# A change to a kernel

A Trainium2 kernel in raw Bass. Each change is traced through the code before it is run; then its result is given, and at the end why.

## The inputs

From the reference program:

~~~python
kernel_name = 'mk_prb_d2_jaxref_r8_4517a7'
~~~

The reference program's inputs, by name, type and shape:

~~~text
L0_attn_h: float32 [16, 256, 128]
L0_attn_Wqvk: float32 [128, 384]
L0_attn_Wo: float32 [128, 128]
L0_ffn_router_w: float32 [8, 128]
L0_ffn_router_b: float32 [8]
L0_ffn_W: float32 [8, 128, 256]
L0_ffn_V: float32 [8, 128, 256]
L0_ffn_W_out: float32 [8, 256, 128]
L1_attn_Wq: float32 [8, 16, 16]
L1_attn_Wk: float32 [8, 16, 16]
L1_attn_Wv: float32 [8, 16, 16]
L1_attn_W1: float32 [128, 128]
L1_attn_W2: float32 [128, 128]
L1_attn_gn_w: float32 [128]
L1_attn_gn_b: float32 [128]
L1_ffn_Wr: float32 [128, 8]
L1_ffn_br: float32 [8]
L1_ffn_W1: float32 [8, 128, 512]
L1_ffn_b1: float32 [8, 512]
L1_ffn_W2: float32 [8, 512, 128]
L1_ffn_b2: float32 [8, 128]
~~~

## The kernel

This version passes the check below. Parts that the changes do not touch are left out, as marked.

~~~python
from contextlib import ExitStack
import concourse.bass as bass
from concourse import mybir
F32 = mybir.dt.float32
F32R = mybir.dt.float32r
BF16 = mybir.dt.bfloat16
U32 = mybir.dt.uint32
ALU = mybir.AluOpType
ACT = mybir.ActivationFunctionType
AX = mybir.AxisListType
ds = bass.ds
P = 128
B, S, D = 16, 256, 128
N = B * S
NT = N // P
TB = S // P
EPS = 1e-5
H0, HD0 = 16, 8
H1, HD1 = 8, 16
E = 8
# ... lines 21 to 26 stand in the diff
NEG = -1e30
GH = 4
G0 = B * H0 // GH
G1 = B * H1 // GH
MIDDLE = 4
GPB0 = H0 // GH
RING = 8
PAIRS = RING // 2
# ... lines 35 to 37 left out
NB = N // BLK
TPB = BLK // P
# ... lines 40 to 43 left out
def build(nc, a, out):
    ctx = ExitStack()
    with ctx:
        def sb(name, shape, dt=F32, where=ctx):
            return where.enter_context(nc.sbuf_tensor(name, shape, dt))
        def sem(name):
            return ctx.enter_context(nc.semaphore(name))
        def dram(name, shape, dt=F32):
            return nc.dram_tensor(name, shape, dt, kind="Internal").ap()
        qk_parts = dram("qk_parts", [B, 2, 3, P, S], BF16)
# ... lines 54 to 62 stand in the diff
        before = sb("before", [P, P], BF16)
        ones_h = sb("ones_h", [P, P], BF16)
        moments = sb("moments", [P, NT, 2])
# ... lines 66 to 77 left out
        rank_e = sb("rank_e", [P, 2, E])
        eps = sb("eps", [P, 1])
        warm = sb("warm", [P, 1])
        rb1_s = sb("rb1_s", [P, H1])
# ... lines 82 to 88 stand in the diff
        w_k = sb("w_k", [P, P], where=era)
# ... lines 90 to 96 stand in the diff
        r_a = sb("r_a", [P, 2, NT, E], where=era)
        r_b = sb("r_b", [P, 2, NT, E], where=era)
        r_s = sb("r_s", [P, 8, 2, NT], where=era)
        rank = sb("rank", [P, NT, E], where=era)
# ... lines 101 to 111 stand in the diff
        wv_tok = sb("wv_tok", [P, 2, TB, D], where=era)
        wvn = sb("wvn", [P, 2, S], where=era)
        rden = sb("rden", [P, 2, TB, GH], where=era)
# ... lines 115 to 119 left out
        with ExitStack() as part:
            tables = sb("tables", [P, 3, P], where=part)
            stats = sb("stats", [P, 4, TB, 6], where=part)
            mom0 = sb("mom0", [P, 4, TB, 2], where=part)
            xn_ring = sb("xn_ring", [P, 4, TB, D], where=part)
# ... lines 125 to 127 left out
        with ExitStack() as part:
            stats1 = sb("stats1", [P, NT, 6], where=part)
            o_ring = sb("o_ring", [P, 2, S], where=part)
            probs = sb("probs", [P, 2, 3, 512], where=part)
        era.close()
        era = ExitStack()
        x_hl = sb("x_hl", [P, 2, N], where=era)
        w1_h = sb("w1_h", [P, E, FH1], where=era)
        w1_l = sb("w1_l", [P, E, FH1], where=era)
        w_raw = sb("w_raw", [P, 2, FH1], where=era)
        w1_first = sb("w1_first", [P, FH1], where=era)
        gT = sb("gT", [P, 2 * P], where=era)
        with ExitStack() as part:
            logits1 = sb("logits1", [P, NT, E], where=part)
            gam = sb("gam", [P, 2, S], where=part)
            v1 = sb("v1", [P, NT, H1, HD1], where=part)
            sg = sb("sg", [P, NT, D], where=part)
# ... lines 145 to 149 left out
            order = sb("order", [P, NT, E, E], where=part)
# ... lines 151 to 175 left out
        ps = ctx.enter_context(nc.psum_tensor("ps", [P, 8, 512], F32))
        x_in = [sem(f"x_in{c}") for c in range(len(ARRIVE) - 1)]
        w_in, late_in, experts_in = sem("w_in"), sem("late_in"), sem("experts_in")
        zeroed = sem("zeroed")
# ... lines 180 to 187 left out
        kept = [sem(f"kept{v}") for v in range(4)]
# ... lines 189 to 203 left out
        out_done = sem("out_done")
        scattered, expert_rows, xgt_mm, xgt_put = (sem(n) for n in ("scattered", "expert_rows", "xgt_mm", "xgt_put"))
# ... lines 206 to 211 stand in the diff
        p1_mm = sem("p1_mm")
        qk1_mm, qk1_scaled, qk1_hi, qk1_res, qk1_mid, qk1_lo = (
# ... lines 214 to 232 left out
        def num(g): return g[0] * RING + g[1]
        def div(g, by): return g[0] * (RING // by) + g[1] // by
        def plus(g, k): return g[0], g[1] + k
        def at(g, size): return g[1] % size
        def known(g): return isinstance(g[0], int)
# ... lines 238 to 252 left out
        def past(g, n):
            return not known(g) or num(g) >= n
# ... lines 255 to 258 left out
        def within(g, total):
            return not known(g) or num(g) < total
        def wait_kept(eng, times):
            for v in range(4):
                eng.wait_ge(kept[v], times * 16 * B // 4)
# ... lines 264 to 292 left out
        EARLY, LATE = slice(0, NT * 3 // 4), slice(NT * 3 // 4, NT)
        TAIL0 = 4
        TAIL1 = 7
        SUMS = 5
        PARTS = 8
        GATES = G1 + 1
        def ps_t(u): return ps[:, 4 * u, 0:S]
        def ps_qk(u): return ps[:, 4 * u + 1, :]
        def ps_v(u): return ps[:, 4 * u + 3, 0:TB * (D + E)].rearrange("p (t c) -> p t c", t=TB)
        def ps_s(c): return ps[:, c, :]
        def ps_st(c): return ps[:, 3 + c, :]
        def ahead_of_all(g): return known(g) and num(g) == 1
        ps_o = ps[:, 6, 0:S]
        ps_tok = ps[:, 6, S:2 * S]
        ps_wv = ps[:, 7, P:P + S]
        ps_m = ps[0:2 * GH, 7, 0:P]
        def ps_count(n): return ps[:, 6 + n, S:2 * S]
        qk_rows = qk_parts.rearrange("b c i (d a h) t -> b c (i d) a (h t)", d=HD0, a=2)
        @block.sync
        def _(sp):
# ... lines 313 to 319 stand in the diff
            def keep_parts(b, v):
                sp.wait_ge(qk_lo, b + 1 + CREDIT)
                sp.dma_start(qk_parts[ds(b, 1)].rearrange("o c i p t -> p (o c i) t"), qk_p[:, v, :, :, :].rearrange("p c i t -> p (c i) t"))\
                  .then_inc(qk_stored[v], 16)
            def load_pair(b, half, r):
                rows = 3 * HD0
                src = qk_rows[ds(b, 1), 1, :, half].rearrange("o r c -> (o r) c")
                sp.dma_start(k_st[0:R0, r, :, :].rearrange("p h t -> p (h t)"), src.unsqueeze(1).broadcast_to([rows, 3, 2 * GH * S]))\
                  .then_inc(stack_in[r], 16)
                src = qk_rows[ds(b, 1), 0, :, half].rearrange("o (i d) c -> (o d) i c", d=HD0)
                for j in range(3):
# ... lines 331 to 337 stand in the diff
            def load_expert(which, e):
                w, name = expert_weights[which]
                sp.dma_start(w[:, ds(e, 1), :, :], a[name][:, ds(e, 1), :, :]).then_inc(experts_in, 16)
            def keep0(b, v):
# ... lines 342 to 348 stand in the diff
            for b in range(4):
                keep0(b, b)
# ... lines 351 to 360 left out
            def move_max(g):
                r = at(g, RING)
                sp.wait_ge(mneg_done, num(g) + 1)
                sp.dma_start(q_st[R0:R0 + 1, r // 2, (r % 2) * GH:(r % 2) * GH + GH, :]
                             .rearrange("o h (t q) -> o (h t) q", t=TB),
                             m_neg[:, r % 4, :]).then_inc(mrow_in[r % 4], 16)
# ... lines 367 to 375 stand in the diff
                    load_pair(div(far, GPB0), at(far, GPB0) // 2, at(far, RING) // 2)
            run_slots(sp, G0, slot, lambda: None, peel=2)
            sp.wait_ge(x1_done, 2)
            sp.dma_start(gam[:, :, :], a["gam"]).then_inc(late_in, 16)
# ... lines 380 to 389 left out
            def keep_x(b, v):
                sp.wait_ge(xl_put, b + 1 + CREDIT)
                sp.dma_start(x_hl[:, :, ds(b * S, S)], xr[:, v, :, :]).then_inc(kept[v], 16)
# ... lines 393 to 398 left out
            def load_queries(b, r, loaded):
                rows = 3 * HD1
# ... lines 401 to 404 left out
            def load_keys(b, r, loaded):
                rows = 3 * HD1
                for first, end, parts in ((0, 2, 3), (2, 3, 2)):
                    src = qk1_rows[ds(b, 1), 1, first * HD1:end * HD1].rearrange("o d c -> (o d) c")
                    n = (end - first) * HD1
                    sp.dma_start(k1_st[first * rows:first * rows + n * parts, ds(r, 1), :, :].rearrange("p o h t -> p (o h t)"),
                                 src.unsqueeze(1).broadcast_to([n, parts, H1 * S])).then_inc(loaded, 16)
# ... lines 412 to 457 left out
            def load_gate(j, e):
                sp.dma_start(gate_b[:, e, :], gate_rows[e:e + 1, ds(j * BLK, BLK)].broadcast_to([P, BLK])).then_inc(gate_in[e], 16)
# ... lines 460 to 482 left out
        def _(pool):
# ... lines 484 to 488 left out
            nc.gpsimd.memset(v_ring[:, :, :, :, :], 1.0).then_inc(zeroed, 1)
            nc.gpsimd.memset(ones_h[:, :], 1.0).then_inc(zeroed, 1)
# ... lines 491 to 502 stand in the diff
            run_sequences(pool, low0)
            def put_values(b, u):
# ... lines 505 to 511 left out
            def scatter(first, end):
                for t in range(first, min(end, NT)):
                    for c in range(2):
# ... lines 515 to 531 stand in the diff
            scatter(0, FIRST)
            for b in range(B - 1):
                if b + 2 < B:
                    pool.wait_ge(pv_done, (b + 1) * GPB0)
# ... lines 536 to 558 stand in the diff
                nc.gpsimd.tensor_tensor(qk1_p[:, v, :, 2, :], qk1_rest[:, u, :, :], qk1_p[:, v, :, 1, :], ALU.subtract).then_inc(qk1_lo, 1)
                pool.wait_ge(sg_put, b + 1)
                nc.gpsimd.tensor_tensor(sg[:, ds(b * TB, TB), :], sg[:, ds(b * TB, TB), :],
                                        gn_b[:, :].unsqueeze(1).broadcast_to([P, TB, D]), ALU.add).then_inc(sg_done, 1)
# ... lines 563 to 575 left out
            def step(b, u, e):
# ... lines 577 to 579 left out
                if more(b, -1) and (not isinstance(b, int) or b >= 1):
                    pool.wait_ge(z_a, b)
                    tiles = z[:, 1 - u % 2, :, :]
                    nc.gpsimd.tensor_tensor(tiles, tiles, gn_w[:, :].unsqueeze(1).broadcast_to([P, TB, D]), ALU.mult).then_inc(z_b, 1)
                    pool.wait_ge(z_b, b)
                    nc.gpsimd.tensor_tensor(tiles, tiles, sg[:, ds((b - 1) * TB, TB), :], ALU.add).then_inc(z_done, 1)
# ... lines 586 to 601 left out
            with pool.Fori(1, 3) as ii:
                for u in range(4):
                    step(ii * 4 + u, u, ii * 2 + u // 2)
                    tiles = ds((ii * 4 + (u - 4)) * (NT // PARTS), NT // PARTS)
                    nc.gpsimd.tensor_tensor(order[:, tiles, :, :], order[:, tiles, :, :],
                                            p1[:, tiles, :].unsqueeze(2).broadcast_to([P, NT // PARTS, E, E]), ALU.mult).then_inc(gates_done, 1)
# ... lines 608 to 611 left out
            def add_expert(j, e):
                pool.wait_ge(yv, j * E + e + 1)
                if e:
                    if e > 1:
                        pool.wait_ge(summed, j * (E - 1) + e - 1)
                    nc.gpsimd.tensor_tensor(acc[:, :], acc[:, :], yt[:, e % 2, :], ALU.add).then_inc(summed, 1)
# ... lines 618 to 627 left out
        def _(act):
            for dst, name in ((ident[:, :], "ident"), (w_q[:, :], "w_q"), (w_k[:, :], "w_k"), (w_vr[:, :], "w_vr"), (rb0[:, :], "rb0")):
                act.dma_start(dst, a[name]).then_inc(w_in, 16)
# ... lines 631 to 661 left out
            def negate_max(g):
                act.wait_ge(mtr_done, num(g) + 1)
                if past(g, 4):
                    act.wait_ge(mrow_in[at(g, 4)], div(g, 4) * 16)
                nc.scalar.activation(m_neg[:, at(g, 4), :], ps_m, ACT.Copy, scale=-1.0).then_inc(mneg_done, 1)
            def evacuate(g):
# ... lines 668 to 670 left out
                nc.scalar.activation(o_ring[:, at(g, 2), :], ps_o, ACT.Copy).then_inc(o_evac, 1)
# ... lines 672 to 680 left out
            def slot(g, late=False):
# ... lines 682 to 693 left out
                if known(g) and num(g) == 1:
                    act.wait_ge(pick_d, 1)
                    nc.scalar.activation(r_s[:, 1, 0, :], r_s[:, 0, 0, :], ACT.Exp).then_inc(pick_e, 1)
            def middle():
                for c in range(SLOTS // 512):
                    act.wait_ge(xgt_mm, c + 1)
                    nc.scalar.activation(xgT[:, c * 512:(c + 1) * 512], ps[:, c, :], ACT.Copy).then_inc(xgt_put, 1)
# ... lines 701 to 709 left out
            def put_down(e):
                act.wait_ge(down_mm, e + 1)
                nc.scalar.activation(y_sb[:, 2 * e:2 * e + 2, :].rearrange("p c d -> p (c d)"), ps[:, 4 + e % 2, 0:2 * D], ACT.Copy)\
                  .then_inc(y_put, 1)
            run_slots(act, G0, slot, middle, peel=2, tail=TAIL0)
            def deviation1(n, tiles):
                act.wait_ge(var_ready, B + n)
                nc.scalar.activation(std[:, tiles], var[:, tiles], ACT.Sqrt).then_inc(std_ready, 1)
# ... lines 718 to 727 left out
            def high_x(b, v):
                act.wait_ge(tr_done, B + b + 1)
                act.wait_ge(p1_mm, b + 1)
                act.wait_ge(kept[v], filled(b, v, 16) + 16 * B // 4)
# ... lines 732 to 762 left out
            def hidden_unit(j, m):
# ... lines 764 to 767 left out
                nc.scalar.activation(r32(f_h[:, m % 4, :]), ps[:, m % 4, :], ACT.Relu).then_inc(f_hi, 1)
            def put_heads(g):
# ... lines 770 to 774 left out
                if past(g, 8):
                    act.wait_ge(z_a, div(g, 2) - 3)
# ... lines 777 to 780 left out
                if past(g, 4):
                    act.wait_ge(ss_done, div(g, 2) - 1)
                nc.scalar.activation(sq[:, u, :, g[1] % 2 * GH * HD1:(g[1] % 2 + 1) * GH * HD1]
                                     .rearrange("p t (h d) -> p t h d", h=GH), heads, ACT.Square).then_inc(ret_put, 1)
            def evacuate1(g):
# ... lines 786 to 788 left out
                nc.scalar.activation(o1_ring[:, at(g, 2), :], ps_o1, ACT.Copy).then_inc(o1_evac, 1)
            act.wait_ge(lg1_put, B + CREDIT)
            def slot(g, late=False):
                u = at(g, 2)
                if known(g) and num(g) == 1:
                    for v in range(3):
                        act.wait_ge(kept[v], 2 * 16 * B // 4)
# ... lines 796 to 819 left out
                if known(g) and num(g) == GATES:
                    act.wait_ge(gt_mm, 1)
                    nc.scalar.activation(gT[:, :], ps_at1, ACT.Copy).then_inc(gt_put, 1)
# ... lines 823 to 842 left out
        def _(dve):
# ... lines 844 to 846 left out
            def variance_of(b, v):
# ... lines 848 to 850 left out
                nc.vector.tensor_scalar(var[:, v * TB:(v + 1) * TB], mom0[:, v, :, 1], EPS, None, ALU.add).then_inc(var_ready, 1)
# ... lines 852 to 854 left out
            def normalise0(b, v):
                dve.wait_ge(rstd_ready, b + 1)
                for t in range(TB):
                    nc.vector.tensor_scalar(xn_ring[:, v, t, :], x[:, ds(b * TB + t, 1), :].rearrange("p o c -> p (o c)"),
                                            mom0[:, v, t, 0:1], rstd[:, v * TB + t:v * TB + t + 1], ALU.subtract, ALU.mult).then_inc(xn_ready, 1)
# ... lines 860 to 864 left out
            def parts0(b, v):
# ... lines 866 to 868 left out
                nc.vector.tensor_tensor(logits0[:, ds(b * TB, TB), :], ps_v(v % 2)[:, :, D:D + E],
                                        rb0[:, :].unsqueeze(1).broadcast_to([P, TB, E]), ALU.add).then_inc(lg_put, 1)
# ... lines 871 to 874 left out
                if more(b, 3):
# ... lines 876 to 878 left out
                    if not isinstance(b, int) or b >= 1:
                        dve.wait_ge(tr_done, b)
                        dve.wait_ge(kept[(v + 3) % 4], filled(b + 3, (v + 3) % 4, 16))
                    normalise0(b + 3, (v + 3) % 4)
# ... lines 883 to 889 stand in the diff
            for first in (0, 2):
                dve.wait_ge(x_in[first // 2], 16)
                for b in (first, first + 1):
# ... lines 893 to 895 left out
                for b in range(first, min(first + 2, 3)):
# ... lines 897 to 902 left out
            def then(instruction):
                step[0] += 1
                instruction.then_inc(routed, 1)
                dve.wait_ge(routed, step[0])
            by_expert = [P, NT, E]
            dve.wait_ge(lg_put, B + CREDIT)
            def mark_best(c):
                left = r_b[:, 0, :, :] if c else logits0[:, :, :]
                if c:
                    then(nc.vector.scalar_tensor_tensor(out=left, in0=picked[:, 0, :, :], scalar=-3e38, in1=logits0[:, :, :],
                                                        op0=ALU.mult, op1=ALU.add))
                best = r_s[:, 2 + c, 0, :]
                then(nc.vector.tensor_reduce(best, left, AX.X, ALU.max))
                then(nc.vector.tensor_tensor(r_a[:, 0, :, :], left, best.unsqueeze(2).broadcast_to(by_expert), ALU.is_equal))
            def pick_first(c):
                then(nc.vector.tensor_tensor(r_a[:, 1, :, :], r_a[:, 0, :, :], rank_e[:, 1, :].unsqueeze(1).broadcast_to(by_expert), ALU.mult))
                then(nc.vector.tensor_reduce(r_s[:, 4, 0, :], r_a[:, 1, :, :], AX.X, ALU.max))
                last = nc.vector.tensor_tensor(picked[:, c, :, :], r_a[:, 1, :, :], r_s[:, 4, 0, :].unsqueeze(2).broadcast_to(by_expert), ALU.is_equal)
                then(last)
                if c:
                    nc.vector.tensor_tensor(chosen[:, :, :], picked[:, 0, :, :], picked[:, 1, :, :], ALU.add).then_inc(counted, 1)
                    nc.vector.tensor_tensor(r_s[:, 0, 0, :], r_s[:, 3, 0, :], r_s[:, 2, 0, :], ALU.subtract).then_inc(pick_d, 1)
            ahead, totals, so_far = r_b[:, 0, :, :], r_a[:, 0, :, :], r_a[:, 1, :, :]
            def take_counts():
                dve.wait_ge(counted, 2)
# ... lines 928 to 934 stand in the diff
                    scan = nc.vector.tensor_tensor_scan(so_far[:, :, e], ones_t[:, :], totals[:, :, e], 0.0, ALU.mult, ALU.add)
                then(scan)
                then(nc.vector.tensor_tensor(r_b[:, 1, :, :], so_far, totals, ALU.subtract))
                then(nc.vector.tensor_tensor(rank[:, :, :], ahead, r_b[:, 1, :, :], ALU.add))
            def pick_places():
                for c in range(2):
                    nc.vector.tensor_tensor(r_a[:, c, :, :], picked[:, c, :, :], rank[:, :, :], ALU.mult)
                    last = nc.vector.tensor_tensor(r_b[:, c, :, :], picked[:, c, :, :], rank_e[:, 0, :].unsqueeze(1).broadcast_to(by_expert), ALU.mult)
                then(last)
            def index_in():
                nc.vector.tensor_reduce(place, r_a[:, :, :, :], AX.X, ALU.add)
# ... lines 946 to 958 stand in the diff
                then(nc.vector.reciprocal(pick_p[:, 0, :], r_s[:, 2, 0, :]))
                then(nc.vector.tensor_tensor(pick_p[:, 1, :], r_s[:, 1, 0, :], pick_p[:, 0, :], ALU.mult))
            def centre_values():
                w_v = w1_raw[:, 2 * P:3 * P].rearrange("p (h d) -> p h d", h=H1)
                then(nc.vector.tensor_reduce(rb1_s[:, 0:H1], w_v, AX.X, ALU.add))
                then(nc.vector.scalar_tensor_tensor(out=w_v, in0=rb1_s[:, 0:H1].unsqueeze(2).broadcast_to([P, H1, HD1]), scalar=-1.0 / HD1,
                                                    in1=w_v, op0=ALU.mult, op1=ALU.add))
            def split_layer1(parts, src):
                hi, lo = parts
                then(nc.vector.tensor_copy(r32(hi[:, :]), src))
# ... lines 969 to 972 left out
            def row_max_first(g):
                dve.wait_ge(s_done, num(g) + 1)
                if past(g, 2):
                    dve.wait_ge(mtr_done, num(g) - 1)
                first = 3 if ahead_of_all(g) else 0
                nc.vector.tensor_reduce(m8[:, at(g, 2), :, 0], ps[:, first, :].rearrange("p (h k) -> p h k", h=GH), AX.X, ALU.max)
            def row_max_second(g):
                first = 3 if ahead_of_all(g) else 0
# ... lines 981 to 988 left out
            def variance_of(tiles):
                dve.wait_ge(x1_done, tiles.stop // (NT // 8))
                for t in range(tiles.start, tiles.stop):
                    nc.vector.bn_aggr(moments[:, t, :], stats1[:, t, :]).then_inc(moments_done, 1)
                dve.wait_ge(moments_done, NT + tiles.stop)
                nc.vector.tensor_scalar(var[:, tiles], moments[:, tiles, 1], EPS, None, ALU.add).then_inc(var_ready, 1)
            def slot(g, late=False):
                if known(g) and num(g) == 1:
                    take_counts()
                if within(plus(g, 3), G0):
                    row_max_first(plus(g, 3))
                if past(g, 2) and within(plus(g, -2), G0):
                    divide(plus(g, -2))
                if within(plus(g, 3), G0):
                    row_max_second(plus(g, 3))
                if known(g) and num(g) == 0:
                    pick_first(1)
                if known(g) and num(g) == 3:
                    count_ahead()
# ... lines 1008 to 1025 stand in the diff
                if k == 0 and past(g, 8):
                    dve.wait_ge(wv_mm, div(g, GPB0) - 1)
                heads = ps_tok.rearrange("p (t h r) -> p t h r", t=TB, h=GH)
                nc.vector.reciprocal(rden[:, at(g, 2), :, :], heads[:, :, :, HD0]).then_inc(inverted, 1)
                dve.wait_ge(inverted, num(g) + 1)
                nc.vector.tensor_tensor(wv_tok[:, u, :, k * GH * HD0:(k + 1) * GH * HD0].rearrange("p t (h d) -> p t h d", h=GH),
                                        heads[:, :, :, 0:HD0], rden[:, at(g, 2), :, :].unsqueeze(3).broadcast_to([P, TB, GH, HD0]), ALU.mult).then_inc(wv_put, 1)
            def add_attention(b):
                dve.wait_ge(wo_mm, b + 1)
                tiles = x[:, ds(b * TB, TB), :]
                nc.vector.tensor_tensor(tiles, tiles, ps_wv.rearrange("p (t c) -> p t c", t=TB), ALU.add).then_inc(x_attn, 1)
# ... lines 1037 to 1054 stand in the diff
                    tile = ds(k * (NT // 8) + v, 1)
# ... lines 1056 to 1061 stand in the diff
                        dve.wait_ge(gated, e)
                    nc.vector.tensor_tensor(act_t[:, :, :].rearrange("p c t -> p (c t)"), ps[:, 2 + e % 2, :],
                                            act_s[:, :, :].rearrange("p c t -> p (c t)"), ALU.mult).then_inc(gate_s, 1)
# ... lines 1065 to 1067 left out
                    nc.vector.tensor_tensor(act_g[:, e % 2, :, :].rearrange("p c t -> p (c t)"), ps[:, e % 2, :],
                                            act_t[:, :, :].rearrange("p c t -> p (c t)"), ALU.mult).then_inc(gated, 1)
# ... lines 1070 to 1075 left out
            run_slots(dve, G0, slot, middle, peel=2, tail=TAIL0)
            def shift_of(n, tiles):
                dve.wait_ge(std_ready, B + n)
                nc.vector.reciprocal(rstd[:, tiles], std[:, tiles]).then_inc(rstd_ready, 1)
                dve.wait_ge(rstd_ready, B + 2 * n - 1)
                nc.vector.scalar_tensor_tensor(out=shift[:, tiles], in0=moments[:, tiles, 0], scalar=-1.0, in1=rstd[:, tiles],
                                               op0=ALU.mult, op1=ALU.mult).then_inc(rstd_ready, 1)
            shift_of(1, EARLY)
            def normalise(b, u):
                t = b * TB
                nc.vector.tensor_scalar(xn1_ring[:, u, 0, :], x[:, ds(t, 1), :].rearrange("p o c -> p (o c)"),
                                        moments[:, ds(t, 1), 0], rstd[:, ds(t, 1)], ALU.subtract, ALU.mult).then_inc(xn_ready, 1)
# ... lines 1088 to 1091 left out
            normalise(0, 0)
            normalise(1, 1)
            dve.wait_ge(tr_done, B + 1)
# ... lines 1095 to 1101 stand in the diff
                nc.vector.tensor_tensor(qk1_rest[:, v % 2, :, :], qk1_s[:, v % 2, :, :], qk1_p[:, v, :, 0, :], ALU.subtract).then_inc(qk1_res, 1)
            def parts(b, v):
                u = v % 2
                dve.wait_ge(qk1_mm, b + 1)
                dve.wait_ge(qk1_res, b + 1)
                nc.vector.tensor_tensor(qk1_s[:, u, :, :], ps_qk1(u).rearrange("p (c t) -> p c t", c=2), gam[:, :, :], ALU.mult).then_inc(qk1_scaled, 1)
# ... lines 1108 to 1111 left out
                nc.vector.tensor_tensor(logits1[:, ds(b * TB, TB), :], p1_both(u)[:, :, 2 * D:PROJ1],
                                        rb1[:, :].unsqueeze(1).broadcast_to([P, TB, E]), ALU.add).then_inc(lg1_put, 1)
# ... lines 1114 to 1132 left out
            def slot(g, late=False):
                u = at(g, 2)
                if known(g) and num(g) == 1:
                    for v in range(2):
                        dve.wait_ge(kept[v], 2 * 16 * B // 4)
                if within(g, G1):
# ... lines 1139 to 1141 left out
                    nc.vector.tensor_tensor(sc[:, u, 0:2, :].rearrange("p c (h t) -> p (c h) t", h=GH),
                                            ps[:, 3 * u:3 * u + 2, :].rearrange("p c (h t) -> p (c h) t", h=GH),
                                            upto[:, :].unsqueeze(1).broadcast_to([P, 2 * GH, P]), ALU.mult).then_inc(masked, 1)
# ... lines 1145 to 1152 left out
                if b is not None:
# ... lines 1154 to 1159 left out
                    nc.vector.tensor_tensor(z[:, v, :, :].rearrange("p t (h d) -> p t h d", h=H1),
                                            ret[:, (g[1] - 5) // 2 % 4, :, :].rearrange("p t (h d) -> p t h d", h=H1),
                                            rs1[:, v, :, :].unsqueeze(3).broadcast_to([P, TB, H1, HD1]), ALU.mult).then_inc(z_a, 1)
                b, v = due(g, 8), half_ring(g, 8)
                if b is not None:
                    dve.wait_ge(at_put, b + 1)
                    tiles = x[:, ds(b * TB, TB), :]
                    nc.vector.tensor_tensor(tiles, tiles, at1_ring[:, v, :, :], ALU.add).then_inc(x_attn, 1)
# ... lines 1168 to 1210 left out
            def sum_before(k):
                tiles = slice(k * NT // SUMS, (k + 1) * NT // SUMS)
                dve.wait_ge(gates_done, 1 + -(-tiles.stop * PARTS // NT))
# ... lines 1214 to 1216 left out
            def keep_experts():
# ... lines 1218 to 1220 left out
                nc.vector.tensor_tensor(gates[:, :, :], up_to, p1[:, :, :], ALU.mult).then_inc(gates_done, 1)
            run_slots(dve, G1, slot, tail=TAIL1)
            def gate_expert(j, e):
# ... lines 1224 to 1232 left out
                nc.vector.scalar_tensor_tensor(out=acc[:, :] if e == 0 else yt[:, e % 2, :], in0=ps[:, 4 + e % 2, :], scalar=b2[:, e:e + 1],
                                               in1=gate_b[:, e, :], op0=ALU.add, op1=ALU.mult).then_inc(yv, 1)
            def finish(j):
                dve.wait_ge(acc_turned, j + 1)
                tiles = x[:, ds(j * TPB, TPB), :]
                nc.vector.tensor_tensor(tiles, tiles, ps[:, 6, :].rearrange("p (t c) -> p t c", t=TPB), ALU.add).then_inc(x2_done, 1)
# ... lines 1239 to 1255 left out
            nc.vector.tensor_tensor(acc[:, :], acc[:, :], yt[:, (E - 1) % 2, :], ALU.add).then_inc(summed, 1)
            finish(NB - 1)
        @block.tensor
        def _(pe):
# ... lines 1260 to 1284 left out
            def scores(g):
                r = at(g, RING)
                qs, ks = (st[:, r // 2, (r % 2) * GH:(r % 2) * GH + GH, :] for st in (q_st, k_st))
                if r % 2 == 0:
                    pe.wait_ge(stack_in[r // 2], div(g, RING) * 64 + 64)
                dst = ps_st if ahead_of_all(g) else ps_s
                if past(g, 2):
                    pe.wait_ge(max_done, 1 if known(g) and num(g) == 2 else num(g))
# ... lines 1293 to 1304 left out
            def turn_max(g):
# ... lines 1306 to 1308 left out
                if g[1] % GPB0 == 1 and past(g, 9):
                    pe.wait_ge(wvn_done, div(plus(g, -9), GPB0) + 1)
                if g[1] % GPB0 == 2 and past(g, 10):
                    pe.wait_ge(x_attn, div(plus(g, -10), GPB0) + 1)
                nc.tensor.transpose(ps_m, m8[:, at(g, 2), :, :].rearrange("p h t -> p (h t)"), ident[:, :]).then_inc(mtr_done, 1)
            def scores_t(g):
# ... lines 1315 to 1325 left out
                pe.wait_ge(mrow_in[r % 4], div(g, 4) * 16 + 16)
# ... lines 1327 to 1333 left out
            def weigh(g):
                k, u = at(g, GPB0), at(g, RING) // GPB0
                pe.wait_ge(exp_done, num(g) + 1)
                if k == 0:
                    pe.wait_ge(v_here, div(g, GPB0) + 1)
# ... lines 1339 to 1387 left out
            def turn_heads(b, u):
                pe.wait_ge(wv_put, b * GPB0 + GPB0)
                if not isinstance(b, int) or b >= 1:
                    pe.wait_ge(x_attn, b)
                for t in range(TB):
                    last = nc.tensor.transpose(ps_wv[:, t * P:(t + 1) * P], wv_tok[:, u, t, :], ident[:, :])
                last.then_inc(wv_mm, 1)
            def attention_out(b, u):
                pe.wait_ge(wvn_done, b + 1)
                for t in range(TB):
                    last = nc.tensor.matmul(ps_wv[:, t * P:(t + 1) * P], wvn[:, u, t * P:(t + 1) * P], w_o[:, :], start=True, stop=True)
                last.then_inc(wo_mm, 1)
            def middle():
                n = MIDDLE * RING
                pe.wait_ge(experts_in, 2 * E * 16)
                pe.wait_ge(expert_rows, 16)
# ... lines 1404 to 1410 stand in the diff
                def up(e):
                    if e >= 2:
                        pe.wait_ge(gated, e - 1)
                    for m, bank in ((0, e % 2), (1, 2 + e % 2)):
                        for c in range(2):
                            last = nc.tensor.matmul(ps[:, bank, c * CAP:(c + 1) * CAP], w_up[:, e, m, c * P:(c + 1) * P],
                                                    xgT[:, e * CAP:(e + 1) * CAP], start=True, stop=True)
                    last.then_inc(up_mm, 1)
                def down(e):
                    pe.wait_ge(gated, e + 1)
                    if e >= 2:
                        pe.wait_ge(y_put, e - 1)
                    for t in range(CAP // P):
                        for c in range(2):
                            last = nc.tensor.matmul(ps[:, 4 + e % 2, t * D:(t + 1) * D], act_g[:, e % 2, c, t * P:(t + 1) * P],
# ... lines 1426 to 1432 left out
                pe.wait_ge(y_put, E)
# ... lines 1434 to 1466 left out
            def scores1(g):
                r, u = at(g, RING), at(g, 2)
                qs, ks = (st[:, r // 2, u * GH:(u + 1) * GH, :] for st in (q1_st, k1_st))
                if r % 2 == 0:
                    pe.wait_ge(stack1_in[r // 2], div(g, RING) * 80 + 80)
# ... lines 1472 to 1479 left out
            def weigh1(g, projected=None):
# ... lines 1481 to 1485 left out
                if not known(g):
                    pe.wait_ge(v1_here, div(g, 2) - 2)
# ... lines 1488 to 1520 left out
            def slot(g, late=False):
# ... lines 1522 to 1529 left out
                if b is not None:
                    pe.wait_ge(o1_evac, G1 if not within(plus(g, -2), G1) else num(g) - 1)
# ... lines 1532 to 1552 left out
                if b is not None:
                    pe.wait_ge(z_done, b + 1)
                    pe.wait_ge(ret_put, G1 if not within(plus(g, -3), G1) else num(g) - 2)
# ... lines 1556 to 1607 left out
def prepare(inputs, np):
    i = {k: np.ascontiguousarray(v) for k, v in inputs.items()}
    at = np.arange(P)
    tables = np.zeros((P, 3, P), np.float32)
# ... lines 1612 to 1616 left out
    place = np.arange(S)
    gam = np.stack([np.tile(gamma[:, None] ** k, (HD1, 1)) for k in (place[None, :], -place[None, :])], axis=1)
    def rows(v):
        return np.ascontiguousarray(np.broadcast_to(v, (P,) + v.shape))
    def by_depth(w, heads):
        return np.ascontiguousarray(w.reshape(P, heads, -1).transpose(0, 2, 1).reshape(P, P))
    def diagonal(w):
        m = np.zeros((H1, HD1, H1, HD1), np.float32)
# ... lines 1625 to 1628 left out
    return {
        "h": np.ascontiguousarray(i["L0_attn_h"].reshape(NT, P, D).transpose(1, 0, 2)),
        "ident": np.eye(P, dtype=np.float32),
        "tables": tables,
        "upto": (at[:, None] <= at[None, :]).astype(np.float32),
        "w_q": by_depth(qvk[:, 0:D], H0),
        "w_k": by_depth(qvk[:, 2 * D:3 * D], H0),
# ... lines 1636 to 1641 stand in the diff
        "w1_raw": np.concatenate([by_depth(diagonal(i["L1_attn_Wq"]), H1), by_depth(diagonal(i["L1_attn_Wk"]), H1),
                                  diagonal(i["L1_attn_Wv"]), i["L1_attn_W1"], i["L1_ffn_Wr"]], axis=1),
        "w2_a": i["L1_attn_W2"],
        "gn_w": rows(i["L1_attn_gn_w"]),
        "gn_b": rows(i["L1_attn_gn_b"]),
        "rb1": rows(i["L1_ffn_br"]),
        "gam": gam.astype(np.float32),
        "w1_e": np.concatenate([i["L1_ffn_b1"][None], i["L1_ffn_W1"].transpose(1, 0, 2)[1:]], axis=0),
        "w1_first": np.concatenate([np.zeros((1, E, FH1), np.float32), np.broadcast_to(i["L1_ffn_W1"][:, 0], (P - 1, E, FH1))], axis=0),
        "w2_e": np.ascontiguousarray(i["L1_ffn_W2"].reshape(E, FC, P, D).transpose(2, 0, 1, 3).reshape(P, E, FC * D)),
        "b2": np.ascontiguousarray(i["L1_ffn_b2"].T),
    }
~~~

## The check

Each version is built for the chip and then run in the instruction-level simulator with its race detector on. The run must end, and the outputs must be finite and agree with the reference within bounds. A version can fail by a data race, a semaphore race, a deadlock, NaN or inf, wrong values, a read of memory that it has not written, or a refusal by the build. The simulator fills memory that was never written with NaN and refuses most reads of bytes that still belong to an earlier tile.

## Change 1, to the kernel above

~~~diff
--- before.py
+++ after.py
@@ -21,6 +21,9 @@
 FH0 = 256
 CAP = 256
 SLOTS = E * CAP
+XW = D + 2
+NOWHERE = 1e6
+CLEARS = 8
 FH1 = 512
 FC = FH1 // P
 TOP_P = 0.8
@@ -54,9 +57,9 @@
         x = sb("x", [P, NT, D])
         ident = sb("ident", [P, P])
         upto = sb("upto", [P, P])
-        x_slots = dram("x_slots", [SLOTS, D])
+        x_slots = dram("x_slots", [SLOTS, XW])
         gate_rows = dram("gate_rows", [E, N])
-        y_slots = dram("y_slots", [SLOTS + P, D])
+        y_tok = dram("y_tok", [2 * N, D])
         ident_h = sb("ident_h", [P, P], BF16)
         mask_qk = sb("mask_qk", [P, P], BF16)
         mask_kq = sb("mask_kq", [P, P], BF16)
@@ -82,7 +85,7 @@
         gates = sb("gates", [P, NT, E])
         pick_p = sb("pick_p", [P, 2, NT])
         era = ExitStack()
-        xn = sb("xn", [P, NT, D], where=era)
+        xn = sb("xn", [P, NT, XW], where=era)
         v_all = sb("v_all", [P, NT, H0, HD0], where=era)
         logits0 = sb("logits0", [P, NT, E], where=era)
         w_q = sb("w_q", [P, P], where=era)
@@ -90,7 +93,9 @@
         w_vr = sb("w_vr", [P, D + E], where=era)
         rb0 = sb("rb0", [P, E], where=era)
         w_o = sb("w_o", [P, D], where=era)
-        zero = sb("zero", [P, D], where=era)
+        zero = sb("zero", [P, 512], where=era)
+        empty_row = sb("empty_row", [P, XW], where=era)
+        ids = sb("ids", [P, NT], where=era)
         w_up = sb("w_up", [P, E, 2, FH0], where=era)
         w_dn = sb("w_dn", [P, E, 2, D], where=era)
         picked = sb("picked", [P, 2, NT, E], where=era)
@@ -101,11 +106,12 @@
         chosen = sb("chosen", [P, NT, E], BF16, where=era)
         ones_t = sb("ones_t", [P, NT], where=era)
         slot_in = sb("slot_in", [P, 2, NT], U32, where=era)
-        slot_out = sb("slot_out", [P, 2, NT], U32, where=era)
-        y_more = sb("y_more", [P, NT, D], where=era)
-        xg = y_more[:, 0:SLOTS // P, :]
-        xgT = y_more[:, SLOTS // P:NT, :].rearrange("p t c -> p (t c)")
-        y_sb = xg
+        tok_out = sb("tok_out", [P, SLOTS // P], U32, where=era)
+        at_once = sb("at_once", [P, SLOTS // P * XW + SLOTS], where=era)
+        xg = at_once[:, 0:SLOTS // P * XW].rearrange("p (c d) -> p c d", d=XW)
+        xgT = at_once[:, SLOTS // P * XW:]
+        y_sb = at_once[:, 0:SLOTS].rearrange("p (c d) -> p c d", d=D)
+        y_more = at_once[:, 0:NT * D].rearrange("p (c d) -> p c d", d=D)
         act_s = sb("act_s", [P, 2, FH0], where=era)
         act_t = sb("act_t", [P, 2, FH0], where=era)
         act_g = sb("act_g", [P, 2, 2, FH0], where=era)
@@ -206,6 +212,7 @@
         up_mm, sig_done, gate_s, gated, down_mm, y_put = (sem(n) for n in ("up_mm", "sig_done", "gate_s", "gated", "down_mm", "y_put"))
         routed, counted, indexed, pick_d, pick_e = (sem(n) for n in ("routed", "counted", "indexed", "pick_d", "pick_e"))
         gathered = [sem(f"gathered{u}") for u in range(2)]
+        cleared, y_out, last_rows = sem("cleared"), sem("y_out"), sem("last_rows")
         x1_half = sem("x1_half")
         mixed = sem("mixed")
         xh_put, xl_put = sem("xh_put"), sem("xl_put")
@@ -313,7 +320,7 @@
             for c, part_in in enumerate(x_in):
                 tiles = slice(ARRIVE[c] * TB, ARRIVE[c + 1] * TB)
                 sp.dma_start(x[:, tiles, :], a["h"][:, tiles, :]).then_inc(part_in, 16)
-            for dst, name in ((tables[:, :, :], "tables"), (rank_e[:, :, :], "rank_e"), (w_o[:, :], "w_o"),
+            for dst, name in ((tables[:, :, :], "tables"), (rank_e[:, :, :], "rank_e"), (ids[:, :], "ids"), (w_o[:, :], "w_o"),
                               (w1_raw[:, :], "w1_raw"), (upto[:, :], "upto"), (w2_a[:, :], "w2_a"), (gn_w[:, :], "gn_w"),
                               (gn_b[:, :], "gn_b"), (rb1[:, :], "rb1"), (b2[:, :], "b2")):
                 sp.dma_start(dst, a[name]).then_inc(late_in, 16)
@@ -331,7 +338,7 @@
                     sp.dma_start(q_st[j * rows:(j + 1) * rows, r, :, :].rearrange("p h t -> p (h t)"), src).then_inc(stack_in[r], 16)
             def keep_xn(b, v):
                 sp.wait_ge(xn_ready, (b + 1) * TB)
-                sp.dma_start(xn[:, ds(b * TB, TB), :], xn_ring[:, v, :, :]).then_inc(kept[v], 16)
+                sp.dma_start(xn[:, ds(b * TB, TB), 0:D], xn_ring[:, v, :, :]).then_inc(kept[v], 16)
             for b in range(3):
                 keep_xn(b, b)
             expert_weights = ((w_up, "w_up"), (w_dn, "w_dn"))
@@ -342,7 +349,7 @@
                 if more(b, 3):
                     keep_xn(b + 3, (v + 3) % 4)
                 if isinstance(b, int) and b - (B - 4) in (0, 1):
-                    sp.wait_ge(zeroed, 6)
+                    sp.wait_ge(zeroed, 8)
                     sp.wait_ge(qk_stored[0], 32)
                     load_pair(0, b % 2, b % 2)
                 keep_parts(b, v)
@@ -367,9 +374,23 @@
             for n in range(2):
                 move_max((0, n))
                 load_pair(1, n, 2 + n)
+            def clear(c):
+                rows = y_tok.rearrange("(p r) d -> p (r d)", p=P).rearrange("p (c n k) -> p c n k", c=CLEARS, k=512)
+                sp.dma_start(rows[:, c], zero[:, :].unsqueeze(1).broadcast_to([P, 2 * N * D // P // CLEARS // 512, 512])).then_inc(cleared, 16)
+            def bring_experts(k, brought):
+                sp.wait_ge(y_out, SLOTS // P * 16)
+                for c, y in enumerate((xn, y_more)):
+                    sp.dma_start(y[:, ds(k * (NT // 8), NT // 8), 0:D],
+                                 y_tok[ds(k * (N // 8) + c * N, N // 8)].rearrange("(t p) d -> p t d", p=P)).then_inc(brought, 16)
             def slot(g, late=False):
                 if within(plus(g, 2), G0):
                     move_max(plus(g, 2))
+                if known(g) and 0 <= num(g) - 2 < CLEARS:
+                    clear(num(g) - 2)
+                if late and g[1] % GPB0 == 0:
+                    bring_experts(div(plus(g, -(MIDDLE + 1) * RING), GPB0), gathered[g[1] // GPB0 % 2])
+                if known(g) and num(g) >= G0 - RING and g[1] % GPB0 == 2:
+                    bring_experts((num(g) - (G0 - RING)) // GPB0 + 6, last_rows)
                 if g[1] % 2 == 1 and within(plus(g, 7), G0):
                     far = plus(g, 7)
                     sp.wait_ge(st_done, num(g) + 1)
@@ -491,12 +512,13 @@
             nc.gpsimd.memset(zero[:, :], 0.0).then_inc(zeroed, 1)
             nc.gpsimd.memset(ones_t[:, :], 1.0).then_inc(zeroed, 1)
             nc.gpsimd.memset(eps[:, :], EPS).then_inc(zeroed, 1)
-            pool.wait_ge(zeroed, 5)
+            nc.gpsimd.memset(empty_row[:, 0:D], 0.0).then_inc(zeroed, 1)
+            nc.gpsimd.memset(empty_row[:, D:XW], NOWHERE).then_inc(zeroed, 1)
+            pool.wait_ge(zeroed, 7)
             nc.gpsimd.memset(k_st[64:P, :, :, :], 1.0).then_inc(zeroed, 1)
-            pool.wait_ge(zeroed, 6)
+            pool.wait_ge(zeroed, 8)
             pool.dma_start(x_slots.rearrange("(c p) d -> p c d", p=P),
-                           zero[:, :].unsqueeze(1).broadcast_to([P, SLOTS // P, D])).then_inc(scattered, 16)
-            pool.dma_start(y_slots[SLOTS:SLOTS + P], zero[:, :]).then_inc(scattered, 16)
+                           empty_row[:, :].unsqueeze(1).broadcast_to([P, SLOTS // P, XW])).then_inc(scattered, 16)
             def low0(b, v):
                 pool.wait_ge(qk_mid, b + 1)
                 nc.gpsimd.tensor_tensor(qk_p[:, v, :, 2, :], qk_rest[:, v % 2, :, :], qk_p[:, v, :, 1, :], ALU.subtract).then_inc(qk_lo, 1)
@@ -515,17 +537,13 @@
                         pool.indirect_dma_start(out=x_slots, out_offset=bass.IndirectOffsetOnAxis(ap=slot_in[:, c, t:t + 1], axis=0),
                                                 in_=xn[:, t, :], in_offset=None, bounds_check=SLOTS - 1, oob_is_err=False)\
                             .then_inc(scattered, 16)
-            def gather(first, end):
-                for t in range(first, min(end, NT)):
-                    k = t // (NT // 8)
-                    if k >= 2 and t % (NT // 8) == 0:
-                        pool.wait_ge(gathered[k % 2], k // 2 * 16 * 2 * NT // 8)
-                    for c in range(2):
-                        pool.indirect_dma_start(out=(xn, y_more)[c][:, t, :], out_offset=None, in_=y_slots,
-                                                in_offset=bass.IndirectOffsetOnAxis(ap=slot_out[:, c, t:t + 1], axis=0))\
-                            .then_inc(gathered[k % 2], 16)
+            def give_back(e):
+                pool.wait_ge(y_put, e + 1)
+                for c in range(2 * e, 2 * e + 2):
+                    pool.indirect_dma_start(out=y_tok, out_offset=bass.IndirectOffsetOnAxis(ap=tok_out[:, c:c + 1], axis=0),
+                                            in_=y_sb[:, c, :], in_offset=None, bounds_check=2 * N - 1, oob_is_err=False).then_inc(y_out, 16)
             pool.wait_ge(indexed, 1)
-            pool.wait_ge(scattered, 32)
+            pool.wait_ge(scattered, 16)
             wait_kept(pool, 1)
             FIRST, EACH = 3, 5
             LAST = -(-(NT - FIRST) // EACH) - 1
@@ -536,23 +554,19 @@
                     put_values(b + 2, b % 2)
                 scatter(FIRST + b * EACH, FIRST + (b + 1) * EACH)
                 if b == LAST:
-                    pool.wait_ge(scattered, 32 + 16 * 2 * NT)
+                    pool.wait_ge(scattered, 16 + 16 * 2 * NT)
                     pool.dma_start(xg, x_slots.rearrange("(c p) d -> p c d", p=P)).then_inc(expert_rows, 16)
                 if b == 7:
-                    pool.wait_ge(y_put, E)
-                    pool.dma_start(y_slots[0:SLOTS].rearrange("(c p) d -> p c d", p=P), y_sb).then_inc(expert_rows, 16)
                     pool.wait_ge(indexed, 2)
-                    pool.wait_ge(expert_rows, 32)
-                    pool.wait_ge(xgt_put, SLOTS // 512)
-                if b >= 7:
-                    gather((b - 7) * EACH, (b - 6) * EACH)
-            for u in range(2):
-                pool.wait_ge(gathered[u], 4 * 16 * 2 * NT // 8)
+                    pool.wait_ge(cleared, CLEARS * 16)
+                    for e in range(E):
+                        give_back(e)
+            pool.wait_ge(last_rows, 4 * 16)
             for c, y in enumerate((xn, y_more)):
-                nc.gpsimd.tensor_tensor(y[:, LATE, :], y[:, LATE, :], pick_p[:, c, LATE].unsqueeze(2).broadcast_to([P, NT // 4, D]), ALU.mult)\
+                nc.gpsimd.tensor_tensor(y[:, LATE, 0:D], y[:, LATE, 0:D], pick_p[:, c, LATE].unsqueeze(2).broadcast_to([P, NT // 4, D]), ALU.mult)\
                     .then_inc(mixed, 1)
             pool.wait_ge(mixed, 2)
-            nc.gpsimd.tensor_tensor(xn[:, LATE, :], xn[:, LATE, :], y_more[:, LATE, :], ALU.add).then_inc(mixed, 1)
+            nc.gpsimd.tensor_tensor(xn[:, LATE, 0:D], xn[:, LATE, 0:D], y_more[:, LATE, :], ALU.add).then_inc(mixed, 1)
             def last_parts(b, v):
                 u = v % 2
                 pool.wait_ge(qk1_mid, b + 1)
@@ -883,7 +897,7 @@
                 if more(b, 4):
                     variance_of(b + 4, v)
                 if isinstance(b, int) and b == B - 4:
-                    dve.wait_ge(late_in, 10 * 16)
+                    dve.wait_ge(late_in, 11 * 16)
                     for dst, src in ((ident_h, ident[:, :]), (mask_qk, tables[:, 0, :]), (mask_kq, tables[:, 1, :]), (before, tables[:, 2, :])):
                         nc.vector.tensor_copy(dst[:, :], src).then_inc(consts_ready, 1)
                     nc.vector.memset(ps[:, 6, :], 0.0).then_inc(consts_ready, 1)
@@ -928,7 +942,8 @@
                 for n, dst in enumerate((ahead, totals)):
                     last = nc.vector.tensor_copy(dst, ps_count(n).rearrange("p (t e) -> p t e", e=E))
                 last.then_inc(counted, 1)
-            place, expert, full, row, keep = (r_s[:, k, :, :] for k in (3, 4, 5, 6, 7))
+            place, expert, full, row = (r_s[:, k, :, :] for k in (3, 4, 5, 6))
+            second = r_s[:, 7, 0, 0:SLOTS // P]
             def count_ahead():
                 dve.wait_ge(counted, 3)
                 for e in range(E):
@@ -946,13 +961,15 @@
                 then(nc.vector.tensor_reduce(expert, r_b[:, :, :, :], AX.X, ALU.add))
                 nc.vector.scalar_tensor_tensor(out=row, in0=expert, scalar=float(CAP), in1=place, op0=ALU.mult, op1=ALU.add)
                 then(nc.vector.tensor_scalar(full, place, CAP - 0.5, float(2 * SLOTS), ALU.is_gt, ALU.mult))
+                nc.vector.tensor_copy(xn[:, :, D], ids[:, :])
+                nc.vector.tensor_copy(xn[:, :, D + 1], expert[:, 1, :])
                 nc.vector.tensor_tensor(slot_in[:, :, :], row, full, ALU.add).then_inc(indexed, 1)
             def index_out():
-                dve.wait_ge(indexed, 1)
-                nc.vector.tensor_scalar(keep, place, CAP - 0.5, None, ALU.is_lt)
-                then(nc.vector.tensor_scalar(full, row, float(-SLOTS), None, ALU.add))
-                then(nc.vector.tensor_tensor(row, full, keep, ALU.mult))
-                nc.vector.tensor_scalar(slot_out[:, :, :], row, float(SLOTS), None, ALU.add).then_inc(indexed, 1)
+                dve.wait_ge(expert_rows, 16)
+                then(nc.vector.tensor_tensor(second.rearrange("p (e u) -> p e u", e=E), xg[:, :, D + 1].rearrange("p (e u) -> p e u", e=E),
+                                             rank_e[:, 0, :].unsqueeze(2).broadcast_to([P, E, SLOTS // P // E]), ALU.is_equal))
+                nc.vector.scalar_tensor_tensor(out=tok_out[:, :], in0=second, scalar=float(N), in1=xg[:, :, D], op0=ALU.mult, op1=ALU.add)\
+                    .then_inc(indexed, 1)
             def weigh_experts():
                 dve.wait_ge(pick_e, 1)
                 then(nc.vector.tensor_scalar(r_s[:, 2, 0, :], r_s[:, 1, 0, :], 1.0, None, ALU.add))
@@ -1008,18 +1025,16 @@
                     pick_places()
                 if known(g) and num(g) == 4:
                     index_in()
-                if known(g) and num(g) == 8:
-                    index_out()
                 if known(g) and num(g) == 10:
                     weigh_experts()
+                if g[1] % GPB0 == 3 and past(g, 7):
+                    add_attention(div(plus(g, -7), GPB0))
+                if late and within(g, G0) and g[1] % GPB0 >= 2:
+                    add_expert(div(plus(g, -(MIDDLE + 1) * RING), GPB0), g[1] // GPB0 % 2, g[1] % GPB0 - 2)
+                if late and within(g, G0) and g[1] % GPB0 == 3:
+                    stats_of(div(plus(g, -(MIDDLE + 1) * RING), GPB0))
                 if known(g) and num(g) == G0 - 1:
                     variance_of(EARLY)
-                if g[1] % GPB0 == 3 and past(g, 7):
-                    add_attention(div(plus(g, -7), GPB0))
-                if late and within(g, G0) and g[1] % GPB0 < 2:
-                    add_expert(div(plus(g, -(MIDDLE + 1) * RING), GPB0), g[1] // GPB0 % 2, g[1] % GPB0)
-                if late and within(g, G0) and g[1] % GPB0 == 2:
-                    stats_of(div(plus(g, -(MIDDLE + 1) * RING), GPB0))
             def divide(g):
                 k, u = at(g, GPB0), at(g, RING) // GPB0
                 dve.wait_ge(o_turned, num(g) + 1)
@@ -1037,18 +1052,18 @@
             def add_expert(k, u, c):
                 if c == 0:
                     dve.wait_ge(x_attn, k * 2 + 2)
-                    dve.wait_ge(gathered[u], (k - u) * 64 + 128)
+                    dve.wait_ge(gathered[u], (k - u) * 16 + 32)
                 for v in range(NT // 8):
                     tile = ds(k * (NT // 8) + v, 1)
                     row = x[:, tile, :].rearrange("p o c -> p (o c)")
-                    nc.vector.scalar_tensor_tensor(out=row, in0=(xn, y_more)[c][:, tile, :].rearrange("p o c -> p (o c)"),
+                    nc.vector.scalar_tensor_tensor(out=row, in0=(xn, y_more)[c][:, tile, 0:D].rearrange("p o c -> p (o c)"),
                                                    scalar=pick_p[:, c, tile], in1=row, op0=ALU.mult, op1=ALU.add).then_inc(x1_half, 1)
                 dve.wait_ge(x1_half, k * (NT // 4) + (c + 1) * (NT // 8))
             def add_mixed(k):
                 dve.wait_ge(mixed, 3)
                 dve.wait_ge(x_attn, k * 2 + 2)
                 tiles = slice(k * NT // 8, (k + 1) * NT // 8)
-                nc.vector.tensor_tensor(x[:, tiles, :], x[:, tiles, :], xn[:, tiles, :], ALU.add).then_inc(x1_half, 1)
+                nc.vector.tensor_tensor(x[:, tiles, :], x[:, tiles, :], xn[:, tiles, 0:D], ALU.add).then_inc(x1_half, 1)
                 dve.wait_ge(x1_half, LATE.start * 2 + k - 5)
             def stats_of(k):
                 for v in range(NT // 8):
@@ -1056,6 +1071,7 @@
                     last = nc.vector.bn_stats(stats1[:, tile, :].rearrange("p o c -> p (o c)"), x[:, tile, :].rearrange("p o c -> p (o c)"))
                 last.then_inc(x1_done, 1)
             def middle():
+                index_out()
                 for e in range(E):
                     dve.wait_ge(sig_done, e + 1)
                     if e >= 1:
@@ -1095,7 +1111,7 @@
             normalise(2, 0)
             low_x(0, 0)
             low_x(1, 1)
-            dve.wait_ge(late_in, 11 * 16)
+            dve.wait_ge(late_in, 12 * 16)
             def rest1(b, v):
                 dve.wait_ge(qk1_hi, b + 1)
                 dve.wait_ge(qk1_lo, b + 1)
@@ -1404,7 +1420,7 @@
                 pe.wait_ge(max_done, n + 3)
                 pe.wait_ge(exp_done, n)
                 for c in range(SLOTS // P):
-                    last = nc.tensor.transpose(ps[:, c // 4, c % 4 * P:(c % 4 + 1) * P], xg[:, c, :], ident[:, :])
+                    last = nc.tensor.transpose(ps[:, c // 4, c % 4 * P:(c % 4 + 1) * P], xg[:, c, 0:D], ident[:, :])
                     if c % 4 == 3:
                         last.then_inc(xgt_mm, 1)
                 pe.wait_ge(xgt_put, SLOTS // 512)
@@ -1636,6 +1652,7 @@
         "w_vr": np.concatenate([qvk[:, D:2 * D], i["L0_ffn_router_w"].T], axis=1),
         "w_o": i["L0_attn_Wo"],
         "rb0": rows(i["L0_ffn_router_b"]),
+        "ids": (at[:, None] + P * np.arange(NT)[None, :]).astype(np.float32),
         "rank_e": rows(np.stack([ex, E - ex]).astype(np.float32)),
         "w_up": np.ascontiguousarray(np.stack([i["L0_ffn_W"], i["L0_ffn_V"]], axis=1).transpose(2, 0, 1, 3)),
         "w_dn": np.ascontiguousarray(i["L0_ffn_W_out"].reshape(E, 2, P, D).transpose(2, 0, 1, 3)),
~~~

### Trace

1. Hunks in order.
- Constants: XW = 130, NOWHERE = 1e6, CLEARS = 8.
- DRAM: `x_slots` rows become 130 wide; `y_slots` becomes `y_tok` [8192, 128].
- `xn` goes from 128 to 130 columns per tile.
- `zero` goes to 512 columns; `empty_row` and `ids` are new.
- `slot_out` becomes `tok_out`. `at_once` (4128 words) holds `xg`, `xgT`, `y_sb` and `y_more`.
- Semaphores `cleared`, `y_out`, `last_rows` are new.
- SP: `ids` load, `keep_xn` into 0:D, `zeroed` 8, `clear`, `bring_experts`.
- Pool: two memsets, a wider fill, `give_back` for `gather`, LATE mixing after `last_rows`.
- DVE: `late_in` 11 and 12, two column copies in `index_in`, `index_out` moved to `middle`, expert adds at slots 2 and 3 of each four, `variance_of(EARLY)` after stats.
- PE: transposes read `xg[:, c, 0:D]`. Host: `ids`.

2. Counts. `late_in`: tables, rank_e, ids, w_o, w1_raw, upto, w2_a, gn_w, gn_b, rb1, b2 make 11, and gam makes 12; both printed DVE waits match. `zeroed`: five memsets, two new, then `k_st`: 7 and 8. Waits in left-out lines are not judged.

3. Clearing. 2·N·D/P = 8192 words per partition, over 8 clears and 512 columns gives n = 2. Slots 2 to 9 issue c = 0 to 7; Pool waits `cleared` 128 before any scatter into `y_tok`. `zero` is ordered by the earlier `sp.wait_ge(zeroed, 8)`. Closed.

4. Indices. A filled slot carries the token id and the expert of its second choice. `second` is 1 where that expert equals slot c's expert c // 2, so `tok_out` = second·4096 + id, unique per choice. An empty slot gives 1e6, above `bounds_check` 8191, and is skipped. Dropped choices keep the cleared zero. `bring_experts` with `(t p)` places row t·128 + p, matching `ids`. `second` needs 16 of 32 columns. Values agree.

5. Column copies. Are `xn[:, :, D]` and D+1 written before the scatter reads them? Both copies precede, on the DVE's strict FIFO, the instruction that raises `indexed` to 1, for which Pool waits. `keep_xn` touches only 0:D, so the bytes are disjoint.

6. Scatter and fill. The fill is one DMA, `scattered` 16; then 64 scatters take it to 16 + 1024, matching `16 + 16 * 2 * NT`. LAST = 5, so `xg` loads at b = 5, `expert_rows` 16. `index_out` waits for that, and the PE middle already needed it. Pool at b = 7 waits `indexed` 2, set at the start of DVE `middle`. No cycle appears.

7. Sharing inside `at_once`. `y_sb` words 0 to 2047 lie over `xg` words 0 to 2079. ACT's first `put_down` waits `down_mm`, which follows `gated` 1, raised after `index_out` on the DVE queue; the PE transposes precede `xgt_put`. `y_more` is written after `y_out` 256, sixteen completed scatters, themselves after `y_put` 8 and so after all uses of `xgT`. Closed.

8. `gathered`. Slot 40 (k = 0) gives `gathered[0]` 32, slot 44 (k = 1) gives `gathered[1]` 32, slot 48 (k = 2) takes `gathered[0]` to 64. The wait `(k - u) * 16 + 32` gives 32, 32, 64. Can k = 2 fill k = 0's wait? SP at slot 48 first runs `move_max` for group 50, which needs the row maximum from DVE slot 47, after the DVE wait at slot 42. Closed. `last_rows` at slots 58 and 62: k = 6 and 7, total 64 = 4·16.

9. DVE order. At slot 62 (k = 5) `x_attn` 12 is needed and 14 batches are already added. Stats of k = 5 fall at slot 63, before `variance_of(EARLY)`, which waits `x1_done` 6. Closed.

10. The second era reuses the first era's bytes. `xn` is the first tensor of the first `era`; after `era.close()` `x_hl` [P, 2, 4096] is the first of the next. They start at the same byte. Before the change `xn` held 32·512 = 16384 bytes, exactly the first plane of `x_hl`. Now it holds 32·520 = 16640. Tile 31 spans 16120 to 16640, its data columns 16120 to 16632. Plane 1 of `x_hl` starts at 16384, so plane 1 columns 0 to 61 now lie on tile 31 of `xn`.

11. Who writes those columns? `keep_x(0, 0)`: `x_hl[:, :, ds(b * S, S)]` with b = 0 writes columns 0 to 255 of both planes. Its printed wait is `xl_put` at 1 + CREDIT, the first low part.

12. Who still uses tile 31? SP brings it at slot 62; Pool multiplies and adds `xn[:, LATE, 0:D]`; `add_mixed(7)` on DVE reads `xn[:, 28:32, 0:D]` after `mixed` 3. Is that read before `low_x(0, 0)`? `add_mixed` is not in the DVE slot. In `middle` it could not be met, because `mixed` follows the last rows. After `run_slots(dve, ...)` come `shift_of(1, EARLY)`, `normalise` 0, 1, 2, `low_x(0, 0)`, `low_x(1, 1)`. The four left-out lines 1088 to 1091 have to define `low_x`, so `add_mixed` hardly fits. It therefore comes after `low_x(0, 0)`.

13. So batch 0's low part can release the DMA into `x_hl` while `xn` tile 31 awaits its mixing or its read. EARLY statistics alone start layer 1, so nothing printed orders `keep_x(0, 0)` after `mixed` or `add_mixed(7)`. In the old layout the LATE tiles lay only under plane 0 from column 3072 on, batches 12 to 15, written much later. SP lines 380 to 389 and 393 to 398 are left out and could hold another wait; none is printed.

14. Remaining overlays. Adding sizes puts `at_once` near byte 73600 and `gam` at 73728 to 75776, on `y_more` tiles 0 to 4. `x1_done` 2 covers k = 0 and 1. `v1` from 75776 meets the LATE tiles of `y_more` only from about tile 20 on, later than before. The net growth is about 2.5 KB; the total cannot be formed from the printed lines.

15. Weighing: counts, indices and waits of the new path hold. The fault found is the 256-byte spill of `xn` under plane 1 of `x_hl`, where the SP DMA for batch 0 and the Pool and DVE accesses of tile 31 have no printed order. A race report is expected first; wrong values would follow from the same spot.

Verdict before the run: it fails with a data race (chance of passing: 27 in 100).

### Result

The version failed with a data race.

~~~text
RaceCondition: Single-core race (core 0)
WRITE(x_hl) without proper synchronization with prior op WRITE(xn) that updates last_rows to 48, but this WRITE only waited on last_rows >= 32. Both are SDMA packets (numbered per (queue, engine) ring, over the whole run, in the order their producers registered them): prior is packets on HWDGE queue of SP (qSPDynamicHW) engines 0,1,2,3,4,5,6,7,8,9,10,11,12,13,14,15 (#277 on engine 0); current is packets on HWDGE queue of SP (qSPDynamicHW) engines 0,1,2,3,4,5,6,7,8,9,10,11,12,13,14,15 (#282 on engine 0): same ring (engine 0), but no packet from #277 up to (not including) #282 carries DMB or WB, [cut]
Prior Instruction I-667 :  SP DMACopy wait:S[y_out]>=256 out=[dt.float32@xn_set+3640:[[4160, 128], [130, 4], [1, 128]]] in=[dt.float32@y_tok_set+458752:[[128, 128], [16384, 4], [1, 128]]] queue=qSPDynamicHW mode=Copy oob_is_err=True cce_op=AluOpType.bypass single_packet=False ant_dge_precooked=True  update:S[last_rows]+=16
Current Instruction I-674 :  SP DMACopy wait:S[xl_put]>=3 out=[dt.float32@x_hl_set:[[8192, 128], [4096, 2], [1, 256]]] in=[dt.float32@xr_set:[[2048, 128], [256, 2], [1, 256]]] queue=qSPDynamicHW mode=Copy oob_is_err=True cce_op=AluOpType.bypass single_packet=False ant_dge_precooked=False  update:S[kept0]+=16
~~~

## Trying a fix

Steps 10 to 13 found this. I-667 is `bring_experts(7)` into `xn` at word 3640, raising `last_rows` to 48; I-674 is `keep_x` for batch 0, waiting `xl_put` 3. The cut ring clause changes nothing. Returned rows need no id columns: pack them into 4096 words.

~~~diff
--- before.py
+++ after.py
@@ -87,4 +87,5 @@
         era = ExitStack()
         xn = sb("xn", [P, NT, XW], where=era)
+        x_back = xn[:, :, :].rearrange("p t c -> p (t c)")[:, 0:NT * D].rearrange("p (t c) -> p t c", c=D)
         v_all = sb("v_all", [P, NT, H0, HD0], where=era)
         logits0 = sb("logits0", [P, NT, E], where=era)
@@ -380,5 +381,5 @@
             def bring_experts(k, brought):
                 sp.wait_ge(y_out, SLOTS // P * 16)
-                for c, y in enumerate((xn, y_more)):
+                for c, y in enumerate((x_back, y_more)):
                     sp.dma_start(y[:, ds(k * (NT // 8), NT // 8), 0:D],
                                  y_tok[ds(k * (N // 8) + c * N, N // 8)].rearrange("(t p) d -> p t d", p=P)).then_inc(brought, 16)
@@ -563,9 +564,9 @@
                         give_back(e)
             pool.wait_ge(last_rows, 4 * 16)
-            for c, y in enumerate((xn, y_more)):
+            for c, y in enumerate((x_back, y_more)):
                 nc.gpsimd.tensor_tensor(y[:, LATE, 0:D], y[:, LATE, 0:D], pick_p[:, c, LATE].unsqueeze(2).broadcast_to([P, NT // 4, D]), ALU.mult)\
                     .then_inc(mixed, 1)
             pool.wait_ge(mixed, 2)
-            nc.gpsimd.tensor_tensor(xn[:, LATE, 0:D], xn[:, LATE, 0:D], y_more[:, LATE, :], ALU.add).then_inc(mixed, 1)
+            nc.gpsimd.tensor_tensor(x_back[:, LATE, :], x_back[:, LATE, :], y_more[:, LATE, :], ALU.add).then_inc(mixed, 1)
             def last_parts(b, v):
                 u = v % 2
@@ -1057,5 +1058,5 @@
                     tile = ds(k * (NT // 8) + v, 1)
                     row = x[:, tile, :].rearrange("p o c -> p (o c)")
-                    nc.vector.scalar_tensor_tensor(out=row, in0=(xn, y_more)[c][:, tile, 0:D].rearrange("p o c -> p (o c)"),
+                    nc.vector.scalar_tensor_tensor(out=row, in0=(x_back, y_more)[c][:, tile, :].rearrange("p o c -> p (o c)"),
                                                    scalar=pick_p[:, c, tile], in1=row, op0=ALU.mult, op1=ALU.add).then_inc(x1_half, 1)
                 dve.wait_ge(x1_half, k * (NT // 4) + (c + 1) * (NT // 8))
@@ -1064,5 +1065,5 @@
                 dve.wait_ge(x_attn, k * 2 + 2)
                 tiles = slice(k * NT // 8, (k + 1) * NT // 8)
-                nc.vector.tensor_tensor(x[:, tiles, :], x[:, tiles, :], xn[:, tiles, 0:D], ALU.add).then_inc(x1_half, 1)
+                nc.vector.tensor_tensor(x[:, tiles, :], x[:, tiles, :], x_back[:, tiles, :], ALU.add).then_inc(x1_half, 1)
                 dve.wait_ge(x1_half, LATE.start * 2 + k - 5)
             def stats_of(k):
~~~

The LATE rows again lie only under plane 0 from column 3072 on. The scatters that read the wide rows are all awaited before `xg` loads, hence before `y_out` reaches 256, so packing overwrites nothing live, and no count or space total moves. The remaining risk is a hidden overlay: `v_all` now ends 256 bytes under `w1_h`, and later first-era tensors moved by about 2.2 KB over left-out ones. A pass is more likely than not. Chance of passing: 72 in 100.

The patched version passed the check.

The run confirms that packing the returned rows cures the race, though the patched version was not run on a chip. Nothing of the change is given up and no wait is added. Words 4096 to 4159 of `xn` still lie under plane 1 of `x_hl`, but hold only wide rows that the scatters have finished reading. The five uses of `x_back` were tested together. What orders the stores of batches 12 to 15 into plane 0 after the last uses of the LATE rows stands in left-out lines, so for that part the passing run is the only evidence. The `v_all` overlay with `w1_h` raised no report; the first writer of `w1_h` is left out.

## Why change 1 failed

The Trainium skill's DMA page gives the rule: DMAs on one queue are not ordered in completion, and only a completion semaphore orders a later write after an earlier one. Before the change `xn` ended exactly where plane 1 begins, so of `xn` batch 0's store touched only tiles 0 and 1, which were consumed early. A chip can be harmed, because either write may land last and Pool and DVE still use tile 31 (not run).

The trace in hindsight. Step 10 decided it, and its recount holds. Steps 13 and 15 set `keep_x` against the Pool and DVE accesses of tile 31; the message pairs it with the SP fill, which step 12 listed. The result settles step 13's doubt: no unprinted SP wait ordered batch 0's store after that fill. Step 12's place for `add_mixed` rested on left-out lines, and the message fits it: `add_mixed` waits `mixed` 3, which follows `last_rows` 64, so with it ahead of `low_x(0, 0)` the store would have been ordered after the fill. Adding sizes as in step 14 gives 73608 for `at_once` and 73728 for `gam`; its net growth of about 2.5 KB is a little high, since the sizes in the first era grow by 594 words, 2376 bytes. The patched version passed, so the check found no further race among the overlays of step 14.

To carry over. When a change widens a tensor whose bytes a later allocation scope reuses, recompute which later tensor, plane and slice now lie over its tiles and over the tensors that moved behind it. Then check that the first write to those bytes is ordered after the last DMA, read and write that the old tensors have on the same bytes.
